# A change to a kernel

A Trainium2 kernel in Tile for eight cores. Each change is traced through the code before it is run; then its result is given, and at the end why.

## The inputs

From the reference program:

~~~python
kernel_name = 'mk_conv_seq_d2_conv_nchw64_06bdce'
~~~

The reference program's inputs, by name, type and shape, before any split over the cores:

~~~text
x: bfloat16 [16, 64, 64, 64]
L0_conv_wq: bfloat16 [64, 64, 1, 1]
L0_conv_q_gamma: bfloat16 [64]
L0_conv_q_beta: bfloat16 [64]
L0_conv_q_mean: bfloat16 [64]
L0_conv_q_var: bfloat16 [64]
L0_conv_wk: bfloat16 [64, 64, 3, 3]
L0_conv_k_gamma: bfloat16 [64]
L0_conv_k_beta: bfloat16 [64]
L0_conv_k_mean: bfloat16 [64]
L0_conv_k_var: bfloat16 [64]
L0_conv_wv: bfloat16 [64, 64, 1, 1]
L0_conv_v_gamma: bfloat16 [64]
L0_conv_v_beta: bfloat16 [64]
L0_conv_v_mean: bfloat16 [64]
L0_conv_v_var: bfloat16 [64]
L0_conv_pos_h: bfloat16 [64, 3, 1]
L0_conv_pos_w: bfloat16 [64, 1, 3]
L0_conv_o_gamma: bfloat16 [64]
L0_conv_o_beta: bfloat16 [64]
L0_conv_o_mean: bfloat16 [64]
L0_conv_o_var: bfloat16 [64]
L1_conv_Wg: bfloat16 [32, 64]
L1_conv_bg: bfloat16 [32]
L1_conv_Wt: bfloat16 [32, 64]
L1_conv_bt: bfloat16 [32]
L1_conv_Wp: bfloat16 [32, 64]
L1_conv_bp: bfloat16 [32]
L1_conv_Ww: bfloat16 [64, 32]
L1_conv_bw: bfloat16 [64]
~~~

## The kernel

This version passes the check below.

~~~python
import ml_dtypes
import numpy as np
import concourse.bass as bass
import concourse.tile as tile
from concourse import mybir
BF = mybir.dt.bfloat16
F32 = mybir.dt.float32
I32 = mybir.dt.int32
ACT = mybir.ActivationFunctionType
ALU = mybir.AluOpType
AX = mybir.AxisListType
EPS = 1e-5
BOUND = 60.0
def input_shard_spec():
    return {"x": (("core_a", "core_b", "hbm"), None, None, None)}
POOL_PV = (2, 5, 8, 7)
def _consts():
    ident = np.eye(128, dtype=np.float32)
    p = np.arange(128)
    ih = np.arange(16)
    m16 = ((p[:, None] // 64 == ih[None, :] // 8) & ((p[:, None] % 64) // 8 == ih[None, :] % 8)).astype(np.float32)
    sab = np.zeros((128, 2, 32), np.float32)
    sab[:, 0, :16] = m16
    sab[:, 1, 16:] = m16
    dsel = np.zeros((128, 2), np.float32)
    dsel[32, 0] = 1.0
    dsel[96, 1] = 1.0
    blk = np.zeros((128, 2), np.float32)
    blk[:64, 0] = 1.0
    blk[64:, 1] = 1.0
    ones = np.zeros((128, 128), np.float32)
    ones[0] = 1.0
    return np.concatenate([ident, -ident, sab.reshape(128, 64), dsel, blk, ones], axis=1)
def kernel(tc, ins, outs):
    nc = tc.nc
    out = outs[0]
    g = {k.replace("L0_conv_", "").replace("L1_conv_", ""): v for k, v in ins.items()}
    cst_np = _consts()
    NCST = cst_np.shape[1]
    cst_d = nc.inline_tensor(cst_np.astype(ml_dtypes.bfloat16), name="consts")
    with (
        tc.sbuf_pool(name="cst", bufs=1) as cp,
        tc.sbuf_pool(name="big", bufs=1) as bp,
        tc.sbuf_pool(name="work", bufs=2) as wp,
        tc.sbuf_pool(name="pp", bufs=4) as ppool,
        tc.tile_pool(name="dr", bufs=1, space=bass.MemoryType.DRAM) as dp,
        nc.allow_low_precision(reason="bf16 attention weights"),
    ):
        xd = [bp.tile([128, 64, 64], BF, name=f"xd{i}") for i in range(2)]
        cst = cp.tile([128, NCST], BF, name="cst")
        wk_n = cp.tile([64, 64, 9], BF, name="wk_n")
        wqv_n = cp.tile([64, 2, 64], BF, name="wqv_n")
        par = cp.tile([32, 128], BF, name="par")
        wl = cp.tile([96, 64], BF, name="wl")
        wwn = cp.tile([64, 128], BF, name="wwn")
        nc.vector.memset(par[:], 0.0)
        nc.vector.memset(wwn[:], 0.0)
        names = [n + s for n in "kqvo" for s in ("_var", "_gamma", "_beta", "_mean")]
        def pload(eng, r, src, rep, n):
            eng.dma_start(
                out=par[r : r + 1, :].rearrange("p (r c) -> p r c", r=rep)[:, :, 0:n],
                in_=src.unsqueeze(0).unsqueeze(0).broadcast_to([1, rep, n]),
            )
        def xload(eng, i, lo, r0, r1):
            s = g["x"][i]
            if lo == 0:
                eng.dma_start(out=xd[i][0:64, r0:r1, :], in_=s[:, r0:r1, :])
            else:
                r1 = min(r1, 63)
                eng.dma_start(out=xd[i][64:128, r0:r1, :], in_=s[:, r0 + 1 : r1 + 1, :])
        nc.sync.dma_start(out=wk_n[:], in_=g["wk"].rearrange("o i a b -> o i (a b)"))
        nc.scalar.dma_start(out=cst[:], in_=cst_d[:, :])
        for r, nm in enumerate(names):
            pload(nc.gpsimd if r % 8 >= 5 else (nc.sync if r % 2 else nc.scalar), r, g[nm][:], 2, 64)
        for k, nm in enumerate(("pos_h", "pos_w")):
            for r in range(2):
                (nc.sync if r else nc.scalar).dma_start(out=par[18 + 3 * k : 21 + 3 * k, 64 * r : 64 * r + 64], in_=g[nm].rearrange("c a b -> (a b) c"))
        pload(nc.gpsimd, 16, g["bt"][:], 4, 32)
        pload(nc.gpsimd, 17, g["bw"][:], 2, 64)
        pload(nc.gpsimd, 24, g["bg"][:], 2, 32)
        for i in range(2):
            for lo in range(2):
                xload(nc.sync if lo else nc.scalar, i, lo, 0, 16)
        for k, nm in enumerate(("wq", "wv")):
            nc.scalar.dma_start(out=wqv_n[:, k, :], in_=g[nm].rearrange("o i a b -> o (i a b)"))
        for i in range(2):
            for lo in range(2):
                xload(nc.sync, i, lo, 16, 64)
        for k, nm in enumerate(("Wt", "Wp", "Wg")):
            nc.sync.dma_start(out=wl[32 * k : 32 * k + 32, :], in_=g[nm][:, :])
        nc.sync.dma_start(out=wwn[:, 0:32], in_=g["Ww"][:, :])
        ident = cst[:, 0:128]
        nident = cst[:, 128:256]
        sab = cst[:, 256:320].rearrange("p (a k) -> p a k", a=2)
        dsel = cst[:, 320:322]
        blk = cst[:, 322:324]
        ones = cst[0:1, 324:452]
        wc = cp.tile([128, 8, 64], BF, name="wc")
        wsc = cp.tile([64, 11, 64], BF, name="wsc")
        nc.vector.memset(wc[64:128, 3:8, :], 0.0)
        for i in range(2):
            nc.vector.memset(xd[i][64:128, 63, :], 0.0)
        kE = bp.tile([128, 66, 66], BF, name="kE")
        vE = bp.tile([128, 66, 66], BF, name="vE")
        vO = bp.tile([128, 66, 64], BF, name="vO")
        for t in (kE, vE):
            nc.vector.memset(t[:, 0, :], 0.0)
            nc.vector.memset(t[:, 65, :], 0.0)
            nc.vector.memset(t[:, 1:65, 0:1], 0.0)
            nc.vector.memset(t[:, 1:65, 65:66], 0.0)
        nc.vector.memset(vO[:, 0, :], 0.0)
        nc.vector.memset(vO[:, 65, :], 0.0)
        q = [bp.tile([128, 512], BF, name=f"q{c}") for c in range(8)]
        xm = [bp.tile([128, 512], BF, name=f"xm{c}") for c in range(8)]
        tha = bp.tile([128, 4096], BF, name="tha")
        fia = bp.tile([128, 4096], BF, name="fia")
        gta = bp.tile([128, 32, 2, 64], BF, name="gta")
        ysl = bp.tile([128, 4096], BF, name="ysl")
        wpr = cp.tile([128, 4, 128], BF, name="wpr")
        nc.vector.memset(wpr[:], 0.0)
        nc.vector.memset(gta[:, :, :, 32:64], 0.0)
        nc.vector.memset(gta[:, :, :, 32:33], 1.0)
        th = [tha[:, 512 * c : 512 * c + 512] for c in range(8)]
        fi = [fia[:, 512 * c : 512 * c + 512] for c in range(8)]
        gt = [gta[:, 4 * c : 4 * c + 4] for c in range(8)]
        with tc.psum_pool(name="ps", bufs=1) as psp:
            cnt = {"l0": 0, "f1": 0, "f2": 0, "acc": 0}
            st = {}
            def bank(b, shape, dtype, name):
                return psp.tile(shape, dtype, name=name, tag=f"{name}_{b}", offset=2048 * b)
            def l0t(shape, dtype, name):
                cnt["l0"] += 1
                return bank(cnt["l0"] % 2, shape, dtype, name)
            def mm2(o, w, rhs, start, stop):
                for h in range(2):
                    s = slice(64 * h, 64 * h + 64)
                    nc.tensor.matmul(o[s], w[:, s], rhs, start=start, stop=stop, skip_group_check=True)
            order = [(1, 0), (2, 0), (1, 1), (2, 1), (1, 2), (2, 2), (0, 0), (0, 1), (0, 2)]
            for n, (a, b) in enumerate(order):
                nc.vector.tensor_copy(wsc[:, n, :], wk_n[:, :, 3 * a + b])
            wtp = l0t([128, 8, 64], BF, "wtp")
            for k in range(3):
                nc.tensor.transpose(wtp[:, k, :], wsc[:, 2 * k : 2 * k + 2].rearrange("p a b -> p (a b)"), ident[:64, :64])
            for k in range(3):
                nc.tensor.transpose(wtp[0:64, 3 + k, :], wsc[:, 6 + k, :], ident[:64, :64])
            for k in range(2):
                nc.tensor.transpose(wtp[0:64, 6 + k, :], wqv_n[:, k, :], ident[:64, :64])
            nc.vector.tensor_copy(wc[:, 0:3, :], wtp[:, 0:3, :])
            nc.vector.tensor_copy(wc[0:64, 3:8, :], wtp[0:64, 3:8, :])
            prm_ps = l0t([128, 32], BF, "prm_ps")
            nc.tensor.transpose(prm_ps[:], par[:], ident[:32, :32])
            prm = cp.tile([128, 32], F32, name="prm")
            nc.vector.tensor_copy(prm[:], prm_ps[:])
            pv4 = prm[:, 0:16].rearrange("p (n s) -> p n s", s=4)
            inv = cp.tile([128, 4], F32, name="inv")
            bia = cp.tile([128, 4], F32, name="bia")
            half = cp.tile([128, 4], F32, name="half")
            nc.vector.memset(half[:], -0.5)
            nc.vector.tensor_scalar(inv[:], pv4[:, :, 0], EPS, None, ALU.add)
            nc.gpsimd.tensor_tensor(inv[:], inv[:], half[:], ALU.pow)
            nc.vector.tensor_tensor(inv[:], inv[:], pv4[:, :, 1], ALU.mult)
            nc.vector.tensor_tensor(bia[:], inv[:], pv4[:, :, 3], ALU.mult)
            nc.vector.tensor_tensor(bia[:], pv4[:, :, 2], bia[:], ALU.subtract)
            nc.vector.tensor_tensor(inv[:, 2:3], inv[:, 2:3], inv[:, 3:4], ALU.mult)
            nc.vector.tensor_tensor(bia[:, 2:3], bia[:, 2:3], inv[:, 3:4], ALU.mult)
            pos = cp.tile([128, 3, 3], F32, name="pos")
            nc.vector.tensor_tensor(pos[:], prm[:, 18:21].unsqueeze(2).broadcast_to([128, 3, 3]), prm[:, 21:24].unsqueeze(1).broadcast_to([128, 3, 3]), ALU.add)
            pos9 = pos[:].rearrange("p a b -> p (a b)")
            bth = cp.tile([128, 1], F32, name="bth")
            bwv = cp.tile([128, 1], F32, name="bwv")
            bgc = cp.tile([128, 1], BF, name="bgc")
            wld = cp.tile([96, 2, 64], BF, name="wld")
            wtT, wpT, wgT, wwT = (wpr[:, k, :] for k in range(4))
            def projw():
                nc.vector.tensor_scalar(bth[:], prm[:, 16:17], 0.5, None, ALU.mult)
                nc.vector.tensor_copy(wld[:], wl[:].unsqueeze(1).broadcast_to([96, 2, 64]))
                nc.vector.tensor_copy(wwn[:, 64:96], wwn[:, 0:32])
                tp = l0t([128, 8, 64], BF, "tp")
                tpf = tp[:].rearrange("p a b -> p (a b)")
                nc.tensor.transpose(tpf[:, 0:96], wld[:].rearrange("p r c -> p (r c)"), ident[:96, :96])
                nc.tensor.transpose(tpf[:, 128:192], wwn[:], ident[:64, :64])
                for i in range(2):
                    sl = slice(64 * i, 64 * i + 64)
                    for k in range(2):
                        nc.vector.tensor_scalar(
                            wpr[sl, k, sl].rearrange("p (r d) -> p r d", r=2),
                            tpf[sl, 32 * k : 32 * k + 32].unsqueeze(1).broadcast_to([64, 2, 32]),
                            0.5 if k == 0 else 1.0, None, ALU.mult,
                        )
                    nc.vector.tensor_copy(wpr[sl, 2, 32 * i : 32 * i + 32], tpf[sl, 64:96])
                    nc.vector.tensor_copy(wpr[sl, 3, sl], tpf[sl, 128:192])
                nc.vector.tensor_copy(bgc[:], prm[:, 24:25])
                bps = l0t([128, 1], F32, "bps")
                nc.tensor.matmul(bps[:], wwT, bgc[:], start=True, stop=True)
                nc.vector.tensor_tensor(bwv[:], bps[:], prm[:, 17:18], ALU.add)
            def convk(c, part):
                r0 = 8 * c
                if part == 0:
                    st["kp"] = l0t([128, 8, 64], F32, "kp")
                kp = st["kp"]
                taps = [(1, 1), (1, 0), (1, 2), (0, 0), (0, 1), (0, 2)]
                for n, (a, b) in list(enumerate(taps))[3 * part : 3 + 3 * part]:
                    widx = b if a == 1 else 3 + b
                    lo = r0 if a == 1 else r0 - 1
                    o0 = max(0, -lo)
                    c0, c1 = (1, 64) if b == 0 else ((0, 63) if b == 2 else (0, 64))
                    for i in range(2):
                        nc.tensor.matmul(
                            kp[64 * i : 64 * i + 64, o0:8, c0:c1], wc[:, widx, :], xd[i][:, lo + o0 : lo + 8, c0 + b - 1 : c1 + b - 1],
                            start=(n == 0), stop=(n == 5), skip_group_check=True,
                        )
            def convk_ev(c, act):
                r0 = 8 * c
                o = kE[:, r0 + 1 : r0 + 9, 1:65]
                if act:
                    nc.scalar.activation(o, st["kp"][:], ACT.Identity, bias=bia[:, 0:1], scale=inv[:, 0:1])
                else:
                    nc.vector.tensor_scalar(o, st["kp"][:], inv[:, 0:1], bia[:, 0:1], ALU.mult, ALU.add)
            def conv1(c, widx, name):
                t = l0t([128, 8, 64], F32, name)
                for i in range(2):
                    nc.tensor.matmul(t[64 * i : 64 * i + 64], wc[:, widx, :], xd[i][:, 8 * c : 8 * c + 8, :], start=True, stop=True, skip_group_check=True)
                return t
            def convq(c):
                qp = conv1(c, 6, "qp")
                nc.scalar.activation(q[c][:].rearrange("p (h w) -> p h w", w=64), qp[:], ACT.Relu, bias=bia[:, 1:2], scale=inv[:, 1:2])
            def convv(c, act):
                r0 = 8 * c
                vp = conv1(c, 7, "vp")
                vd = vE[:, r0 + 1 : r0 + 9, 1:65]
                if act:
                    nc.scalar.activation(vd, vp[:], ACT.Identity, bias=bia[:, 2:3], scale=inv[:, 2:3])
                else:
                    nc.vector.tensor_scalar(vd, vp[:], inv[:, 2:3], bia[:, 2:3], ALU.mult, ALU.add)
                nc.gpsimd.tensor_copy(vO[:, r0 + 1 : r0 + 9, :], vE[:, r0 + 1 : r0 + 9, 1:65])
            def kpos(c):
                r0 = 8 * c
                st["qk", c] = kq = wp.tile([128, 9, 8, 64], BF, name="kq")
                for t in range(9):
                    dy, dx = divmod(t, 3)
                    nc.vector.tensor_scalar(kq[:, t], kE[:, r0 + dy : r0 + dy + 8, dx : dx + 64], 0.0, pos9[:, t : t + 1], ALU.max, ALU.add)
            def qkp(c):
                kq = st["qk", c][:].rearrange("p t h w -> p t (h w)")
                nc.vector.tensor_tensor(kq, kq, q[c][:].unsqueeze(1).broadcast_to([128, 9, 512]), ALU.mult)
            def logits(c):
                kq = st["qk", c]
                lA = l0t([128, 5, 64], F32, "lA")
                lB = l0t([128, 5, 64], F32, "lB")
                for o, t0, t1 in ((lA, 0, 5), (lB, 5, 9)):
                    for b in range(2):
                        for r in range(4):
                            nc.tensor.matmul(
                                o[32 * r : 32 * r + 32, 0 : t1 - t0, :], sab[:, b, :], kq[:, t0:t1, 2 * r + b, :],
                                start=(b == 0), stop=(b == 1), skip_group_check=True, tile_position=(0, 32 * r),
                            )
                st["lg", c] = lA, lB
                mx = wp.tile([128, 2, 64], F32, name="mx")
                nm = wp.tile([128, 64], BF, name="nm")
                nc.vector.tensor_reduce(mx[:, 0, :], lA[:].rearrange("p t n -> p n t"), AX.X, ALU.max)
                nc.vector.tensor_reduce(mx[:, 1, :], lB[:, 0:4].rearrange("p t n -> p n t"), AX.X, ALU.max)
                nc.vector.tensor_tensor(nm[:], mx[:, 0, :], mx[:, 1, :], ALU.max)
                st["nm", c] = nm
            def submax(c):
                lA, lB = st["lg", c]
                nm = st["nm", c]
                for o, n in ((lA, 5), (lB, 4)):
                    mm2(o[:, 0:n], nident, nm[:].unsqueeze(1).broadcast_to([128, n, 64]), False, True)
                P = wp.tile([128, 9, 64], BF, name="P")
                nc.scalar.activation(P[:, 0:5, :], lA[:], ACT.Exp)
                nc.scalar.activation(P[:, 5:9, :], lB[:, 0:4], ACT.Exp)
                st["P", c] = P
            def dens(c):
                P = st["P", c]
                den = st["lg", c][1][:, 4, :]
                for t in range(9):
                    mm2(den, ident, P[:, t, :], t == 0, t == 8)
                rd = wp.tile([128, 64], BF, name="rd")
                nc.vector.reciprocal(rd[:], den)
                nc.vector.tensor_tensor(P[:], P[:], rd[:].unsqueeze(1).broadcast_to([128, 9, 64]), ALU.mult)
                pd = dp.tile([128, 576], BF, name=f"pd{c}")
                nc.sync.dma_start(out=pd[:], in_=P[:].rearrange("p t n -> p (t n)"))
                st["ab", c] = ab = wp.tile([128, 8, 9, 64], BF, name="ab")
                abf = ab[:].rearrange("(g k) s t n -> k g s (t n)", k=8)
                for k in range(8):
                    nc.sync.dma_start(out=abf[k], in_=pd[:].rearrange("(s g) f -> g s f", g=16))
            def vwin(E, r0, dx, dy0, ndy):
                src, c0 = (vO, 0) if dx == 1 else (vE, dx)
                v = src[:, r0 + dy0 : r0 + dy0 + 8, c0 : c0 + 64]
                rs = v.ap[1][0]
                return bass.AP(v.tensor, v.offset, [list(v.ap[0]), [rs, ndy], [rs, 8], [1, 64]])
            def abv(c, dx, d0, nd):
                a = st["ab", c][:].rearrange("p s (a b) n -> p b a s n", b=3)
                return a[:, dx, d0 : d0 + nd]
            def pvp(c):
                for t in POOL_PV:
                    dy, dx = divmod(t, 3)
                    w = abv(c, dx, dy, 1)
                    nc.gpsimd.tensor_tensor(w, vwin(None, 8 * c, dx, dy, 1), w, ALU.mult)
            def pvd(c, dx):
                dys = [dy for dy in range(3) if dy * 3 + dx not in POOL_PV]
                if not dys:
                    return
                w = abv(c, dx, dys[0], len(dys))
                nc.vector.tensor_tensor(w, vwin(None, 8 * c, dx, dys[0], len(dys)), w, ALU.mult)
            sord = [t for t in (0, 3, 6, 1, 4, 7, 2, 5, 8) if t not in POOL_PV] + list(POOL_PV)
            def sig(c, part):
                if part == 0:
                    st["sm"] = l0t([128, 8, 64], F32, "sm")
                for n, t in list(enumerate(sord))[3 * part : 3 + 3 * part]:
                    mm2(st["sm"], ident, st["ab", c][:, :, t, :], n == 0, n == 8)
            def xout(c):
                nc.vector.tensor_scalar(xm[c][:].rearrange("p (h w) -> p h w", w=64), st["sm"][:], bia[:, 3:4], 0.0, ALU.add, ALU.max)
            def pth(c):
                tps = l0t([128, 512], F32, "tps")
                mm2(tps, wtT, xm[c][:], True, True)
                nc.vector.tensor_scalar(th[c], tps[:], bth[:], None, ALU.add)
            def pfi(c):
                fps = l0t([128, 512], F32, "fps")
                mm2(fps, wpT, xm[c][:], True, True)
                nc.vector.tensor_copy(fi[c], fps[:])
            def pgt(c):
                gp = l0t([128, 4, 2, 32], F32, "gp")
                for m in range(4):
                    mm2(gp[:, m].rearrange("p a b -> p (a b)"), xm[c][:, 128 * m : 128 * m + 128], wgT[:, 0:64], True, True)
                nc.vector.tensor_copy(gt[c][:, :, :, 0:32], gp[:])
            acc = {}
            pend = []
            def qk1(o, j, mt, i):
                s = slice(64 * i, 64 * i + 64)
                nc.tensor.matmul(o, fia[s, 128 * mt : 128 * mt + 128], th[j][s, :], start=True, stop=True)
            def av(u):
                j, mt, ps = u
                for i in range(2):
                    nc.tensor.matmul(
                        acc[j][64 * i : 64 * i + 64, :], gta[:, mt, i, :], ps[i],
                        start=(mt == 0), stop=(mt == 31), skip_group_check=True,
                    )
            def unit(j, mt, wide):
                if j not in acc:
                    acc[j] = bank(2 + (j if j < 3 else (j + 1) % 2), [128, 512], F32, "acc")
                if wide:
                    cnt["f2"] += 1
                    ft = bank(4 + 2 * (cnt["f2"] % 2), [128, 2, 512], F32, "fw")
                    pt = ppool.tile([128, 2, 512], BF, tag="p2", name="pw")
                    for i in range(2):
                        qk1(ft[:, i], j, mt, i)
                    nc.scalar.activation(pt[:], ft[:], ACT.Exp)
                    ps = [pt[:, 0], pt[:, 1]]
                else:
                    fts = []
                    for i in range(2):
                        cnt["f1"] += 1
                        fts.append(bank(5 + cnt["f1"] % 3, [128, 512], F32, "ft"))
                        qk1(fts[i][:], j, mt, i)
                    ps = []
                    for i in range(2):
                        pt = ppool.tile([128, 512], BF, tag=f"p1{i}", name="pt")
                        nc.scalar.activation(pt[:], fts[i][:], ACT.Exp)
                        ps.append(pt[:])
                pend.append((j, mt, ps))
                if len(pend) > 2:
                    av(pend.pop(0))
            def flush():
                while pend:
                    av(pend.pop(0))
            flg = {}
            def guard_sq(c):
                for k, t in enumerate((th, fi)):
                    s = bp.tile([128, 512], BF, name=f"sq{k}_{c}")
                    nc.gpsimd.tensor_tensor(s[:], t[c], t[c], ALU.mult)
                    flg[k, c] = s
            def guard1():
                flg["n"] = nrm = l0t([128, 2, 32, 2], F32, "nrm")
                for c in range(8):
                    for k in range(2):
                        for m in range(4):
                            nc.tensor.matmul(nrm[:, k, 4 * c + m, :], flg[k, c][:, 128 * m : 128 * m + 128], blk, start=True, stop=True)
                flg["x"] = mx4 = cp.tile([128, 2, 2], BF, name="mx4")
                nc.vector.tensor_reduce(mx4[:], nrm[:].rearrange("p k m i -> p k i m"), AX.X, ALU.max)
            def guard2():
                mx4 = flg["x"]
                row = l0t([1, 4, 128], F32, "row")
                for k in range(4):
                    nc.tensor.matmul(row[:, k, :], mx4[:].rearrange("p a b -> p (a b)")[:, k : k + 1], ident, start=True, stop=True)
                r4 = cp.tile([1, 4], F32, name="r4")
                r2 = cp.tile([1, 2], F32, name="r2")
                r1 = cp.tile([1, 1], F32, name="r1")
                flg["b"] = fb = cp.tile([1, 1], BF, name="fb")
                flg["i"] = fli = cp.tile([1, 1], I32, name="fli")
                nc.vector.tensor_reduce(r4[:], row[:], AX.X, ALU.max)
                nc.vector.tensor_tensor(r2[:], r4[:, 0:2], r4[:, 2:4], ALU.mult)
                nc.vector.tensor_scalar(r2[:], r2[:], BOUND * BOUND, None, ALU.is_le)
                nc.vector.tensor_tensor(r1[:], r2[:, 0:1], r2[:, 1:2], ALU.mult)
                nc.vector.tensor_scalar(fli[:], r1[:], -1.0, 1.0, ALU.mult, ALU.add)
                nc.vector.tensor_scalar(fb[:], r1[:], -1.0, 1.0, ALU.mult, ALU.add)
            def guard3():
                bc = l0t([128, 1], F32, "bc")
                nc.tensor.matmul(bc[:], ones, flg["b"][:], start=True, stop=True)
                flg["m"] = msk = cp.tile([128, 1], I32, name="msk")
                nc.vector.tensor_copy(msk[:], bc[:])
                flg["r"] = nc.values_load(flg["i"][0:1, 0:1], min_val=0, max_val=1)
            def slow():
                fs = [bank(b, [128, 512], F32, f"sf{b}") for b in range(2)]
                mxs = cp.tile([128, 8], F32, name="mxs")
                mxr = cp.tile([128, 4], BF, name="mxr")
                ngr = cp.tile([1, 512], BF, name="ngr")
                psl = cp.tile([128, 512], BF, name="psl")
                thj = cp.tile([128, 512], BF, name="thj")
                with tc.If(flg["r"] > 0, preferred_fallthrough_block=False):
                    with tc.For_i(0, 8) as j:
                        nc.vector.tensor_copy(thj[:], tha[:, bass.ds(j * 512, 512)])
                        for i in range(2):
                            s = slice(64 * i, 64 * i + 64)
                            for nb in range(4):
                                for mc in range(8):
                                    f = fs[mc % 2]
                                    nc.tensor.matmul(f[:], thj[s, 128 * nb : 128 * nb + 128], fia[s, 512 * mc : 512 * mc + 512], start=True, stop=True)
                                    nc.vector.tensor_reduce(mxs[:, mc : mc + 1], f[:], AX.X, ALU.max)
                                nc.vector.tensor_reduce(mxr[:, nb : nb + 1], mxs[:], AX.X, ALU.max)
                            for nb in range(4):
                                nc.tensor.matmul(fs[0][0:1, 128 * nb : 128 * nb + 128], mxr[:, nb : nb + 1], nident, start=True, stop=True)
                            nc.vector.tensor_copy(ngr[:], fs[0][0:1, :])
                            for mt in range(32):
                                nc.tensor.matmul(fs[0][:], fia[s, 128 * mt : 128 * mt + 128], thj[s, :], start=True, stop=False)
                                nc.tensor.matmul(fs[0][:], ones, ngr[:], start=False, stop=True)
                                nc.scalar.activation(psl[:], fs[0][:], ACT.Exp)
                                nc.tensor.matmul(fs[1][s, :], gta[:, mt, i, :], psl[:], start=(mt == 0), stop=(mt == 31), skip_group_check=True)
                        nc.vector.tensor_copy(ysl[:, bass.ds(j * 512, 512)], fs[1][:])
            def epi_pieces(j):
                s_ = {}
                def e1():
                    s_["Y"] = bp.tile([128, 512], BF, name=f"Y{j}")
                    nc.vector.tensor_copy(s_["Y"][:], acc[j][:])
                def e2():
                    Y = s_["Y"]
                    nc.vector.copy_predicated(Y[:], flg["m"][:].broadcast_to([128, 512]), ysl[:, 512 * j : 512 * j + 512])
                    dps = l0t([128, 4, 2], F32, "dps")
                    wps = l0t([128, 4, 128], F32, "wps")
                    for m in range(4):
                        nc.tensor.matmul(dps[:, m, :], Y[:, 128 * m : 128 * m + 128], dsel, start=True, stop=True)
                        nc.tensor.matmul(wps[:, m, :], Y[:, 128 * m : 128 * m + 128], wwT, start=True, stop=True)
                    rec = wp.tile([128, 4, 2], F32, name="rec")
                    nc.vector.reciprocal(rec[:], dps[:])
                    s_["yT"] = yT = wp.tile([128, 4, 2, 64], BF, name="yT")
                    nc.vector.tensor_tensor(yT[:], wps[:].rearrange("p m (i o) -> p m i o", i=2), rec[:].unsqueeze(3).broadcast_to([128, 4, 2, 64]), ALU.mult)
                def e3():
                    yT = s_["yT"]
                    fin = l0t([128, 512], F32, "fin")
                    nc.tensor.matmul(fin[:], ident, xm[j][:], start=True, stop=False)
                    for m in range(4):
                        nc.tensor.matmul(fin[:, 128 * m : 128 * m + 128], yT[:, m].rearrange("p i o -> p (i o)"), ident, start=False, stop=(m == 3))
                    yo = wp.tile([128, 512], BF, name="yo")
                    nc.vector.tensor_scalar(yo[:], fin[:], bwv[:, 0:1], None, ALU.add)
                    every = wp.tile([128, 8, 512], BF, name="every")
                    with tc.collective(replica_groups=[list(range(8))], shared_outs=[every[:]], sems=1) as cc:
                        (recv,) = cc.sems
                        cc.remote_dma_broadcast_einops(every[:], yo[:], remote_sem=recv, repeat="R p f -> S p R f")
                        cc.wait_inc(recv, 16, acquire=[every[:]])
                    nc.sync.dma_start(
                        out=out.rearrange("(r i) c h w -> (i c) r (h w)", i=2)[:, :, 512 * j : 512 * j + 512], in_=every[:]
                    )
                return [e1, e2, e3]
            E = mybir.EngineType
            with tc.manual_schedule(engines={E.PE, E.Activation, E.DVE, E.Pool}):
                queue = []
                def u():
                    if queue:
                        j, mt = queue.pop(0)
                        unit(j, mt, False)
                for n in range(-2, 8):
                    cv, lo, pv = n + 2, n + 1, n
                    hc, hl, hp = (0 <= z < 8 for z in (cv, lo, pv))
                    early = n < 1
                    u()
                    if hp:
                        pvp(pv)
                    if hc:
                        convk(cv, 0)
                        convk(cv, 1)
                        convk_ev(cv, early)
                    u()
                    if hl:
                        kpos(lo)
                    if hc:
                        convq(cv)
                    u()
                    if hc:
                        convv(cv, early)
                    if hl:
                        qkp(lo)
                    u()
                    if n == -1:
                        projw()
                    if hp:
                        pvd(pv, 0)
                    u()
                    if hl:
                        logits(lo)
                    u()
                    if hl:
                        submax(lo)
                    if hp:
                        pvd(pv, 1)
                    u()
                    if hl:
                        dens(lo)
                    u()
                    if hp:
                        sig(pv, 0)
                    u()
                    if hp:
                        sig(pv, 1)
                    u()
                    if hp:
                        sig(pv, 2)
                        xout(pv)
                    u()
                    if hp:
                        pth(pv)
                    u()
                    if hp:
                        pfi(pv)
                        pgt(pv)
                    u()
                    if hp:
                        js = range(min(pv, 2) + 1)
                        for j in js:
                            for c in ([pv] if j < pv or pv > 2 else range(pv + 1)):
                                queue += [(j, 4 * c + m) for m in range(4)]
                while queue:
                    u()
                flush()
                eps = [epi_pieces(j) for j in range(3)]
                for e in (eps[2], eps[0], eps[1]):
                    e.pop(0)()
                nc.gpsimd.memset(ysl[:], 0.0)
                for c in range(8):
                    guard_sq(c)
                todo = []
                step = 0
                for j in range(3, 8):
                    for mt in range(32):
                        unit(j, mt, True)
                        step += 1
                        if step in (26, 30, 34):
                            (guard1, guard2, guard3)[(step - 26) // 4]()
                        if step == 44:
                            slow()
                            todo = eps[0] + eps[1] + eps[2] + todo
                        if step >= 44 and step % 2 and todo:
                            todo.pop(0)()
                    if j < 7:
                        ep = epi_pieces(j)
                        if step < 44:
                            ep.pop(0)()
                        todo += ep
                flush()
                for e in epi_pieces(7):
                    todo.append(e)
                while todo:
                    todo.pop(0)()
~~~

## The check

Each version is built for the chip and then run in the instruction-level simulator with its race detector on. The run must end, and the outputs must be finite and agree with the reference within bounds. A version can fail by a data race, a semaphore race, a deadlock, NaN or inf, wrong values, a read of memory that it has not written, or a refusal by the build. The simulator fills memory that was never written with NaN and refuses most reads of bytes that still belong to an earlier tile. Tile gives a tile its slot at its first write; tiles of one tag take their slots in the order in which the code first writes them, while other ready work may be reordered; a deadlock over slots is found when the kernel is built.

## Change 1, to the kernel above

~~~diff
--- before.py
+++ after.py
@@ -53,12 +53,17 @@
         par = cp.tile([32, 128], BF, name="par")
         wl = cp.tile([96, 64], BF, name="wl")
         wwn = cp.tile([64, 128], BF, name="wwn")
+        prx = cp.tile([32, 128], BF, name="prx")
+        warm = cp.tile([1, 8], F32, name="warm")
         nc.vector.memset(par[:], 0.0)
+        nc.vector.memset(prx[:], 0.0)
         nc.vector.memset(wwn[:], 0.0)
+        nc.vector.memset(warm[:], 0.0)
+        nc.scalar.activation(warm[:], warm[:], ACT.Exp)
         names = [n + s for n in "kqvo" for s in ("_var", "_gamma", "_beta", "_mean")]
-        def pload(eng, r, src, rep, n):
+        def pload(eng, dst, r, src, rep, n):
             eng.dma_start(
-                out=par[r : r + 1, :].rearrange("p (r c) -> p r c", r=rep)[:, :, 0:n],
+                out=dst[r : r + 1, :].rearrange("p (r c) -> p r c", r=rep)[:, :, 0:n],
                 in_=src.unsqueeze(0).unsqueeze(0).broadcast_to([1, rep, n]),
             )
         def xload(eng, i, lo, r0, r1):
@@ -70,25 +75,28 @@
                 eng.dma_start(out=xd[i][64:128, r0:r1, :], in_=s[:, r0 + 1 : r1 + 1, :])
         nc.sync.dma_start(out=wk_n[:], in_=g["wk"].rearrange("o i a b -> o i (a b)"))
         nc.scalar.dma_start(out=cst[:], in_=cst_d[:, :])
-        for r, nm in enumerate(names):
-            pload(nc.gpsimd if r % 8 >= 5 else (nc.sync if r % 2 else nc.scalar), r, g[nm][:], 2, 64)
-        for k, nm in enumerate(("pos_h", "pos_w")):
-            for r in range(2):
-                (nc.sync if r else nc.scalar).dma_start(out=par[18 + 3 * k : 21 + 3 * k, 64 * r : 64 * r + 64], in_=g[nm].rearrange("c a b -> (a b) c"))
-        pload(nc.gpsimd, 16, g["bt"][:], 4, 32)
-        pload(nc.gpsimd, 17, g["bw"][:], 2, 64)
-        pload(nc.gpsimd, 24, g["bg"][:], 2, 32)
         for i in range(2):
             for lo in range(2):
                 xload(nc.sync if lo else nc.scalar, i, lo, 0, 16)
         for k, nm in enumerate(("wq", "wv")):
-            nc.scalar.dma_start(out=wqv_n[:, k, :], in_=g[nm].rearrange("o i a b -> o (i a b)"))
+            (nc.sync if k else nc.scalar).dma_start(out=wqv_n[:, k, :], in_=g[nm].rearrange("o i a b -> o (i a b)"))
+        for r, nm in enumerate(names):
+            pload(nc.gpsimd if r >= 8 else (nc.sync if r % 2 else nc.scalar), par, r, g[nm][:], 2, 64)
+        for k, nm in enumerate(("pos_h", "pos_w")):
+            for r in range(2):
+                nc.gpsimd.dma_start(out=prx[3 * k : 3 + 3 * k, 64 * r : 64 * r + 64], in_=g[nm].rearrange("c a b -> (a b) c"))
+        pload(nc.gpsimd, prx, 6, g["bt"][:], 4, 32)
+        pload(nc.gpsimd, prx, 7, g["bw"][:], 2, 64)
+        pload(nc.gpsimd, prx, 8, g["bg"][:], 2, 32)
         for i in range(2):
             for lo in range(2):
-                xload(nc.sync, i, lo, 16, 64)
+                xload(nc.sync, i, lo, 16, 32)
         for k, nm in enumerate(("Wt", "Wp", "Wg")):
             nc.sync.dma_start(out=wl[32 * k : 32 * k + 32, :], in_=g[nm][:, :])
         nc.sync.dma_start(out=wwn[:, 0:32], in_=g["Ww"][:, :])
+        for i in range(2):
+            for lo in range(2):
+                xload(nc.sync, i, lo, 32, 64)
         ident = cst[:, 0:128]
         nident = cst[:, 128:256]
         sab = cst[:, 256:320].rearrange("p (a k) -> p a k", a=2)
@@ -148,9 +156,10 @@
             nc.vector.tensor_copy(wc[:, 0:3, :], wtp[:, 0:3, :])
             nc.vector.tensor_copy(wc[0:64, 3:8, :], wtp[0:64, 3:8, :])
             prm_ps = l0t([128, 32], BF, "prm_ps")
+            prm = cp.tile([128, 32], F32, name="prm")
             nc.tensor.transpose(prm_ps[:], par[:], ident[:32, :32])
-            prm = cp.tile([128, 32], F32, name="prm")
             nc.vector.tensor_copy(prm[:], prm_ps[:])
+            prm2 = cp.tile([128, 32], F32, name="prm2")
             pv4 = prm[:, 0:16].rearrange("p (n s) -> p n s", s=4)
             inv = cp.tile([128, 4], F32, name="inv")
             bia = cp.tile([128, 4], F32, name="bia")
@@ -164,15 +173,19 @@
             nc.vector.tensor_tensor(inv[:, 2:3], inv[:, 2:3], inv[:, 3:4], ALU.mult)
             nc.vector.tensor_tensor(bia[:, 2:3], bia[:, 2:3], inv[:, 3:4], ALU.mult)
             pos = cp.tile([128, 3, 3], F32, name="pos")
-            nc.vector.tensor_tensor(pos[:], prm[:, 18:21].unsqueeze(2).broadcast_to([128, 3, 3]), prm[:, 21:24].unsqueeze(1).broadcast_to([128, 3, 3]), ALU.add)
             pos9 = pos[:].rearrange("p a b -> p (a b)")
+            def posw():
+                px_ps = l0t([128, 32], BF, "px_ps")
+                nc.tensor.transpose(px_ps[:], prx[:], ident[:32, :32])
+                nc.vector.tensor_copy(prm2[:], px_ps[:])
+                nc.vector.tensor_tensor(pos[:], prm2[:, 0:3].unsqueeze(2).broadcast_to([128, 3, 3]), prm2[:, 3:6].unsqueeze(1).broadcast_to([128, 3, 3]), ALU.add)
             bth = cp.tile([128, 1], F32, name="bth")
             bwv = cp.tile([128, 1], F32, name="bwv")
             bgc = cp.tile([128, 1], BF, name="bgc")
             wld = cp.tile([96, 2, 64], BF, name="wld")
             wtT, wpT, wgT, wwT = (wpr[:, k, :] for k in range(4))
             def projw():
-                nc.vector.tensor_scalar(bth[:], prm[:, 16:17], 0.5, None, ALU.mult)
+                nc.vector.tensor_scalar(bth[:], prm2[:, 6:7], 0.5, None, ALU.mult)
                 nc.vector.tensor_copy(wld[:], wl[:].unsqueeze(1).broadcast_to([96, 2, 64]))
                 nc.vector.tensor_copy(wwn[:, 64:96], wwn[:, 0:32])
                 tp = l0t([128, 8, 64], BF, "tp")
@@ -189,10 +202,10 @@
                         )
                     nc.vector.tensor_copy(wpr[sl, 2, 32 * i : 32 * i + 32], tpf[sl, 64:96])
                     nc.vector.tensor_copy(wpr[sl, 3, sl], tpf[sl, 128:192])
-                nc.vector.tensor_copy(bgc[:], prm[:, 24:25])
+                nc.vector.tensor_copy(bgc[:], prm2[:, 8:9])
                 bps = l0t([128, 1], F32, "bps")
                 nc.tensor.matmul(bps[:], wwT, bgc[:], start=True, stop=True)
-                nc.vector.tensor_tensor(bwv[:], bps[:], prm[:, 17:18], ALU.add)
+                nc.vector.tensor_tensor(bwv[:], bps[:], prm2[:, 7:8], ALU.add)
             def convk(c, part):
                 r0 = 8 * c
                 if part == 0:
@@ -282,7 +295,7 @@
                 st["ab", c] = ab = wp.tile([128, 8, 9, 64], BF, name="ab")
                 abf = ab[:].rearrange("(g k) s t n -> k g s (t n)", k=8)
                 for k in range(8):
-                    nc.sync.dma_start(out=abf[k], in_=pd[:].rearrange("(s g) f -> g s f", g=16))
+                    (nc.gpsimd if c < 2 and k % 2 else nc.sync).dma_start(out=abf[k], in_=pd[:].rearrange("(s g) f -> g s f", g=16))
             def vwin(E, r0, dx, dy0, ndy):
                 src, c0 = (vO, 0) if dx == 1 else (vE, dx)
                 v = src[:, r0 + dy0 : r0 + dy0 + 8, c0 : c0 + 64]
@@ -296,24 +309,31 @@
                     dy, dx = divmod(t, 3)
                     w = abv(c, dx, dy, 1)
                     nc.gpsimd.tensor_tensor(w, vwin(None, 8 * c, dx, dy, 1), w, ALU.mult)
+                for t in POOL_PV[2:]:
+                    ab = st["ab", c]
+                    o = POOL_PV[POOL_PV.index(t) - 2]
+                    nc.gpsimd.tensor_tensor(ab[:, :, o, :], ab[:, :, o, :], ab[:, :, t, :], ALU.add)
             def pvd(c, dx):
                 dys = [dy for dy in range(3) if dy * 3 + dx not in POOL_PV]
                 if not dys:
                     return
                 w = abv(c, dx, dys[0], len(dys))
                 nc.vector.tensor_tensor(w, vwin(None, 8 * c, dx, dys[0], len(dys)), w, ALU.mult)
-            sord = [t for t in (0, 3, 6, 1, 4, 7, 2, 5, 8) if t not in POOL_PV] + list(POOL_PV)
+            sord = [t for t in (0, 3, 6, 1, 4, 7, 2, 5, 8) if t not in POOL_PV] + list(POOL_PV[:2])
             def sig(c, part):
                 if part == 0:
                     st["sm"] = l0t([128, 8, 64], F32, "sm")
-                for n, t in list(enumerate(sord))[3 * part : 3 + 3 * part]:
-                    mm2(st["sm"], ident, st["ab", c][:, :, t, :], n == 0, n == 8)
+                for n, t in list(enumerate(sord))[3 * part : 3 + 3 * part + part]:
+                    mm2(st["sm"], ident, st["ab", c][:, :, t, :], n == 0, n == len(sord) - 1)
             def xout(c):
                 nc.vector.tensor_scalar(xm[c][:].rearrange("p (h w) -> p h w", w=64), st["sm"][:], bia[:, 3:4], 0.0, ALU.add, ALU.max)
             def pth(c):
                 tps = l0t([128, 512], F32, "tps")
                 mm2(tps, wtT, xm[c][:], True, True)
-                nc.vector.tensor_scalar(th[c], tps[:], bth[:], None, ALU.add)
+                if c == 0:
+                    nc.scalar.activation(th[c], tps[:], ACT.Identity, bias=bth[:])
+                else:
+                    nc.vector.tensor_scalar(th[c], tps[:], bth[:], None, ALU.add)
             def pfi(c):
                 fps = l0t([128, 512], F32, "fps")
                 mm2(fps, wpT, xm[c][:], True, True)
@@ -401,31 +421,46 @@
                 flg["r"] = nc.values_load(flg["i"][0:1, 0:1], min_val=0, max_val=1)
             def slow():
                 fs = [bank(b, [128, 512], F32, f"sf{b}") for b in range(2)]
-                mxs = cp.tile([128, 8], F32, name="mxs")
-                mxr = cp.tile([128, 4], BF, name="mxr")
+                mxs = cp.tile([128, 2, 4], F32, name="mxs")
+                mxa = cp.tile([128, 2, 4], F32, name="mxa")
+                mxr = cp.tile([128, 2, 4], BF, name="mxr")
                 ngr = cp.tile([1, 512], BF, name="ngr")
                 psl = cp.tile([128, 512], BF, name="psl")
                 thj = cp.tile([128, 512], BF, name="thj")
-                with tc.If(flg["r"] > 0, preferred_fallthrough_block=False):
+                fch = cp.tile([128, 512], BF, name="fch")
+                gch = cp.tile([128, 4, 2, 64], BF, name="gch")
+                yac = cp.tile([128, 512], F32, name="yac")
+                gflat = gta[:].rearrange("p m i d -> p (m i d)")
+                with tc.If(flg["r"] > 0):
                     with tc.For_i(0, 8) as j:
                         nc.vector.tensor_copy(thj[:], tha[:, bass.ds(j * 512, 512)])
-                        for i in range(2):
-                            s = slice(64 * i, 64 * i + 64)
-                            for nb in range(4):
-                                for mc in range(8):
-                                    f = fs[mc % 2]
-                                    nc.tensor.matmul(f[:], thj[s, 128 * nb : 128 * nb + 128], fia[s, 512 * mc : 512 * mc + 512], start=True, stop=True)
-                                    nc.vector.tensor_reduce(mxs[:, mc : mc + 1], f[:], AX.X, ALU.max)
-                                nc.vector.tensor_reduce(mxr[:, nb : nb + 1], mxs[:], AX.X, ALU.max)
-                            for nb in range(4):
-                                nc.tensor.matmul(fs[0][0:1, 128 * nb : 128 * nb + 128], mxr[:, nb : nb + 1], nident, start=True, stop=True)
-                            nc.vector.tensor_copy(ngr[:], fs[0][0:1, :])
-                            for mt in range(32):
-                                nc.tensor.matmul(fs[0][:], fia[s, 128 * mt : 128 * mt + 128], thj[s, :], start=True, stop=False)
-                                nc.tensor.matmul(fs[0][:], ones, ngr[:], start=False, stop=True)
-                                nc.scalar.activation(psl[:], fs[0][:], ACT.Exp)
-                                nc.tensor.matmul(fs[1][s, :], gta[:, mt, i, :], psl[:], start=(mt == 0), stop=(mt == 31), skip_group_check=True)
-                        nc.vector.tensor_copy(ysl[:, bass.ds(j * 512, 512)], fs[1][:])
+                        nc.vector.memset(mxa[:], -3.0e38)
+                        nc.vector.memset(yac[:], 0.0)
+                        with tc.For_i(0, 8) as c:
+                            nc.vector.tensor_copy(fch[:], fia[:, bass.ds(c * 512, 512)])
+                            for i in range(2):
+                                s = slice(64 * i, 64 * i + 64)
+                                for nb in range(4):
+                                    f = fs[nb % 2]
+                                    nc.tensor.matmul(f[:], thj[s, 128 * nb : 128 * nb + 128], fch[s, :], start=True, stop=True)
+                                    nc.vector.tensor_reduce(mxs[:, i, nb : nb + 1], f[:], AX.X, ALU.max)
+                            nc.vector.tensor_tensor(mxa[:], mxa[:], mxs[:], ALU.max)
+                        nc.vector.tensor_copy(mxr[:], mxa[:])
+                        with tc.For_i(0, 8) as c:
+                            nc.vector.tensor_copy(fch[:], fia[:, bass.ds(c * 512, 512)])
+                            nc.vector.tensor_copy(gch[:].rearrange("p m i d -> p (m i d)"), gflat[:, bass.ds(c * 512, 512)])
+                            for i in range(2):
+                                s = slice(64 * i, 64 * i + 64)
+                                for nb in range(4):
+                                    nc.tensor.matmul(fs[0][0:1, 128 * nb : 128 * nb + 128], mxr[:, i, nb : nb + 1], nident, start=True, stop=True)
+                                nc.vector.tensor_copy(ngr[:], fs[0][0:1, :])
+                                for m in range(4):
+                                    nc.tensor.matmul(fs[0][:], fch[s, 128 * m : 128 * m + 128], thj[s, :], start=True, stop=False)
+                                    nc.tensor.matmul(fs[0][:], ones, ngr[:], start=False, stop=True)
+                                    nc.scalar.activation(psl[:], fs[0][:], ACT.Exp)
+                                    nc.tensor.matmul(fs[1][s, :], gch[:, m, i, :], psl[:], start=(m == 0), stop=(m == 3), skip_group_check=True)
+                            nc.vector.tensor_tensor(yac[:], yac[:], fs[1][:], ALU.add)
+                        nc.vector.tensor_copy(ysl[:, bass.ds(j * 512, 512)], yac[:])
             def epi_pieces(j):
                 s_ = {}
                 def e1():
@@ -467,52 +502,66 @@
                     if queue:
                         j, mt = queue.pop(0)
                         unit(j, mt, False)
-                for n in range(-2, 8):
-                    cv, lo, pv = n + 2, n + 1, n
+                convk(0, 0)
+                convk(0, 1)
+                convk_ev(0, True)
+                convk(1, 0)
+                convk(1, 1)
+                convk_ev(1, False)
+                posw()
+                kpos(0)
+                convq(0)
+                for c in range(2):
+                    if c:
+                        convq(c)
+                    convv(c, True)
+                qkp(0)
+                for n in range(-1, 8):
+                    cv, lo, pv = n + 3, n + 1, n
                     hc, hl, hp = (0 <= z < 8 for z in (cv, lo, pv))
-                    early = n < 1
+                    early = cv <= 3
                     u()
                     if hp:
                         pvp(pv)
+                    if hl and lo:
+                        kpos(lo)
                     if hc:
                         convk(cv, 0)
                         convk(cv, 1)
                         convk_ev(cv, early)
                     u()
-                    if hl:
-                        kpos(lo)
                     if hc:
                         convq(cv)
                     u()
+                    if hl and lo:
+                        qkp(lo)
                     if hc:
                         convv(cv, early)
-                    if hl:
-                        qkp(lo)
                     u()
                     if n == -1:
                         projw()
-                    if hp:
-                        pvd(pv, 0)
                     u()
                     if hl:
                         logits(lo)
+                    if hp and n > 0:
+                        pvd(pv, 0)
                     u()
                     if hl:
                         submax(lo)
-                    if hp:
+                    if hp and n > 0:
                         pvd(pv, 1)
                     u()
                     if hl:
                         dens(lo)
+                    if hp and n == 0:
+                        pvd(pv, 0)
+                        pvd(pv, 1)
                     u()
                     if hp:
                         sig(pv, 0)
                     u()
                     if hp:
                         sig(pv, 1)
-                    u()
-                    if hp:
-                        sig(pv, 2)
                         xout(pv)
                     u()
                     if hp:
@@ -520,6 +569,8 @@
                     u()
                     if hp:
                         pfi(pv)
+                    u()
+                    if hp:
                         pgt(pv)
                     u()
                     if hp:
~~~

### Trace

1. Hunks in order.
 - New `prx` [32,128] bf16, `warm` [1,8] fp32; memsets; an in-place Exp on `warm`; `pload` gains `dst`.
 - Loads reordered; pos and bt/bw/bg go to `prx` rows 0-8; `xd` rows 16-64 are split at 32.
 - `prm2`, `posw()` with PSUM tag `px_ps`; `projw` reads `prm2` columns 6, 7, 8.
 - `dens`: odd `k` DMAs on gpsimd for `c < 2`.
 - `pvp`: two Pool adds; `sord` of 7; `sig` in two parts; `pth(0)` on ScalarE.
 - `slow()`: nested chunk loops; `fch`, `gch`, `yac`, `mxa` added; `mxs`, `mxr` reshaped; the If loses one argument.
 - Main order: convolutions 0 and 1 in a prologue, `range(-1, 8)`, `cv = n + 3`, `pvd` and `u()` moved.

2. Warm-up. `nc.vector.memset(warm[:], 0.0)` writes all eight elements before `activation(warm, warm, ACT.Exp)`. Same tile, tracked accesses, result finite and never used. Operands are SBUF fp32, legal on ScalarE.

3. `prx` rows. Are all 32 rows written before the transpose? `memset(prx)` covers them, then pos_h goes to 0:3, pos_w to 3:6, and 6, 7, 8 come from `pload`. After `posw`, `prm2[:, 0:3]` and `[:, 3:6]` feed `pos`, column 6 is bt, 7 bw, 8 bg. `par` now holds only rows 0..15 and zeros; the remaining readers of `prm` use `prm[:, 0:16]`. The renamed reads all match.

4. Who writes `prm2` and `pos` first? `posw()` stands before `kpos(0)`, and `projw()` runs at n=-1, later than both. `px_ps` is [128,32] bf16 with a bf16 input, the form of `prm_ps`. Closed by the call order.

5. `xd` coverage. For lo=1, (16,32) copies source 17:33 to 16:32; (32,64) becomes r1=63, source 33:64 to 32:63; row 63 is memset. For lo=0 rows 0:16, 16:32, 32:64 are contiguous. `convk(1)` reads rows up to 15, `convk(2)` rows 15..23, all written.

6. Convolution order. `kpos(c)` reads kE rows 8c..8c+9, so it needs convk c-1, c and c+1. `kpos(0)`: 0 and 1 are in the prologue. n=0: `kpos(1)` needs convk(2), done at n=-1. n=3: `kpos(4)` needs convk(5), done at n=2. n=6: `kpos(7)` needs row 65, memset. `convq(lo)`: q0 and q1 come from the prologue, q2 from n=-1, before `qkp(2)` at n=1. Rows are in time.

7. vE and vO. `pvp(0)` at n=0 reads rows 0..9, needing convv(0) and convv(1), both in the prologue. `pvp(3)` needs convv(4), from n=1. Later convv calls write only rows beyond those read. Nothing is read unwritten.

8. Pool sums. `POOL_PV` is (2,5,8,7). For t=8, `index` 2 gives o=2; for t=7, index 3 gives o=5. So 2+=8 and 5+=7, after the four multiplications. `sord` becomes 0,3,6,1,4,2,5. Part 0 takes [0:3], part 1 [3:7]; start at n=0, stop at n=6. `pvd(c,0)` scales 0,3,6 and `pvd(c,1)` scales 1,4. All nine products appear once. Could one Pool op read stale bytes from another? The Trainium skill warns about a different Q7 core's partitions; here each partition reads itself, and Tile also tracks `ab`. The extra bf16 rounding is of the order already accepted for the products.

9. Is every `pvd` before `sig`? For n=0 both follow `dens(1)`, ahead of `sig(0,0)`. For n>0 they follow `logits` and `submax`. At n=7 `hl` is false, but `hp and n > 0` still runs them. Complete.

10. PSUM banks 0 and 1. `lA` and `lB` take both at `logits`, and `lB` holds its bank until the den read in `dens`. Between them stand only `u()` (banks 2 to 7), `submax` and `pvd`, no `l0t`. `sm` spans `sig(0)` and `sig(1)` with one `u()` between. `kp` is evacuated right after its two parts, and the prologue keeps that order. No crossed allocation.

11. Slots of `wp`, two each. `kq(2)` at n=1 needs `kq(0)` free; its last reader is `logits(0)` at n=-1. `ab(2)`, written at `dens(2)` in n=1, needs `ab(0)` free; its last reader is `sig(0,1)` at n=0. `ab(1)` and `ab(0)` coexist in two slots.

12. Can the Pool DMAs stall a cycle? At n=-1 Pool issues the `ab(0)` DMAs after `pd0` is written from P, which depends on DVE and PE work already earlier in program order. At n=0 `pvp(0)` waits for `ab(0)`, then the copy of convv(3), then the `ab(1)` DMAs. Each wait points backwards. `abf[k]` has 16 partitions through dim 0 and no cast, legal on gpsimd.

13. `pth(0)`: input `tps` in PSUM, output bf16 SBUF, bias `bth` [128,1] fp32 from `projw`. Same value as the vector add.

14. Unit order. The queue is filled after `pgt(pv)`, so `th`, `fi` and `gt` exist before any unit of that chunk; `mt` still runs 0..31 per j. The added `u()` between `pfi` and `pgt` pops only older entries.

15. SBUF in bytes per partition, padded to 32. `cst` pool: 7808 small and weight tiles + 5×1024 (`ngr`, `psl`, `thj`, `fch`, `gch`) + 2048 (`yac`) = 14976. `big`: xd 16384 + kE and vE 17472 + vO 8448 + q, xm, tha, fia, gta, ysl 49152 + sq 16384 + Y 8192 = 116032. `work`: 2×30624 = 61248. `pp`: 16384. Sum 208640 against about 208 KiB, about 4,200 spare. Growth is 4544. It fits, though closely.

16. `slow()`. `mxs[:, i, nb]` is written for all eight cells before `mxa` takes the max; `mxa` and `yac` are memset each j. `gflat` slices of 512 equal 4×2×64, matching `gch`. The group on `fs[1][s]` starts at m=0, stops at m=3, then is added to `yac`; the two halves lie in different quadrants, so a start does not clear the other. `ngr` is refilled for each i. Same max for all chunks, so sums combine exactly. Operands share base partition `s`.

17. Is nesting a build problem? `fs` and `fch` are first written in one inner loop and used in its sibling. How slots are held across sibling loops is not in the printed lines; the earlier version already first wrote `thj` and `fs` inside a loop inside the If. `ysl` is memset beforehand, so a skipped block leaves finite data.

18. Weighing. No ordering or coverage fault was found. The riskiest new access is the Pool add into `ab` planes 2 and 5, closed by `sord` ending in `list(POOL_PV[:2])`; the tight space and the nested loops are the residual doubt. The forecast is a pass.

Verdict before the run: it passes the check (chance of passing: 82 in 100).

### Result

The version passed the check.

## Why change 1 passed

A near version deadlocked:

~~~text
concourse.bass_interp.DeadlockException: Deadlock detected!
Tile qp_268 (needed by I-269, InstMatmult from kernel.py::234) is waiting for a slot of tag 'qp_0' of pool 'ps' (bufs=1); live tiles on the bytes of that tag's free slots: prm_ps_231.
If tiles on the same bytes must be live at the same time, give one of them other bytes, for example with offset= or a larger ring window.
Core 0, ins I-270, InstMatmult from kernel.py::234 deadlocked waiting for instruction I-269, InstMatmult from kernel.py::234 to start in instruction I-270
Core 0, ins I-271, InstActivation from kernel.py::238 deadlocked waiting for instruction I-269, InstMatmult from kernel.py::234 to complete in instruction I-271
[cut]
~~~

From that version to this one (the hunks that bear on the fault; one other is left out):

~~~diff
--- before.py
+++ after.py
@@ -156,8 +156,8 @@
             nc.vector.tensor_copy(wc[:, 0:3, :], wtp[:, 0:3, :])
             nc.vector.tensor_copy(wc[0:64, 3:8, :], wtp[0:64, 3:8, :])
-            prm_ps = l0t([128, 2, 32], BF, "prm_ps")
+            prm_ps = l0t([128, 32], BF, "prm_ps")
             prm = cp.tile([128, 32], F32, name="prm")
-            nc.tensor.transpose(prm_ps[:, 0], par[:], ident[:32, :32])
-            nc.vector.tensor_copy(prm[:], prm_ps[:, 0])
+            nc.tensor.transpose(prm_ps[:], par[:], ident[:32, :32])
+            nc.vector.tensor_copy(prm[:], prm_ps[:])
             prm2 = cp.tile([128, 32], F32, name="prm2")
             pv4 = prm[:, 0:16].rearrange("p (n s) -> p n s", s=4)
@@ -176,6 +176,7 @@
             pos9 = pos[:].rearrange("p a b -> p (a b)")
             def posw():
-                nc.tensor.transpose(prm_ps[:, 1], prx[:], ident[:32, :32])
-                nc.vector.tensor_copy(prm2[:], prm_ps[:, 1])
+                px_ps = l0t([128, 32], BF, "px_ps")
+                nc.tensor.transpose(px_ps[:], prx[:], ident[:32, :32])
+                nc.vector.tensor_copy(prm2[:], px_ps[:])
                 nc.vector.tensor_tensor(pos[:], prm2[:, 0:3].unsqueeze(2).broadcast_to([128, 3, 3]), prm2[:, 3:6].unsqueeze(1).broadcast_to([128, 3, 3]), ALU.add)
             bth = cp.tile([128, 1], F32, name="bth")
@@ -502,6 +503,19 @@
                         j, mt = queue.pop(0)
                         unit(j, mt, False)
-                posw_done = []
-                for n in range(-3, 8):
+                convk(0, 0)
+                convk(0, 1)
+                convk_ev(0, True)
+                convk(1, 0)
+                convk(1, 1)
+                convk_ev(1, False)
+                posw()
+                kpos(0)
+                convq(0)
+                for c in range(2):
+                    if c:
+                        convq(c)
+                    convv(c, True)
+                qkp(0)
+                for n in range(-1, 8):
                     cv, lo, pv = n + 3, n + 1, n
                     hc, hl, hp = (0 <= z < 8 for z in (cv, lo, pv))
@@ -510,7 +524,5 @@
                     if hp:
                         pvp(pv)
-                    if hl:
-                        if lo == 0:
-                            posw()
+                    if hl and lo:
                         kpos(lo)
                     if hc:
~~~

The tight place is the life of the parameter transpose's PSUM tile. `l0t` alternates two bank offsets and the engines follow written order under `manual_schedule`, so a tile still awaiting a use stops the next tile on its bank.

Counting `l0t` calls here: `wtp` takes bank 1, `prm_ps` 0, `kp` of `convk(0)` 1, `kp` of `convk(1)` 0, `px_ps` 1, `qp` of `convq(0)` 0. `prm_ps` ends at `nc.vector.tensor_copy(prm[:], prm_ps[:])`. `px_ps = l0t([128, 32], BF, "px_ps")` gives `posw()` its own tile, and that tile's bank is freed by `convk_ev(0, True)`.

The near version kept `prm_ps[:, 1]` for `posw()`, which ran only when `lo == 0`, at n=-1. At n=-3 `convk(0)` took bank 1 and `convq(0)` bank 0, where `prm_ps` was still live. The message names this pair: `qp_268` needs tag `qp_0` and `prm_ps_231` is live. The matmul stood ahead of the transpose that could end `prm_ps`.

The rule comes from the message and the code. The early `posw()` alone would likely not suffice: with the shared tile, `convk(1)` would want bank 0 first (not run).

On a chip. No chip run of this version is shown, and a pass in the simulator leaves that open.

The trace in hindsight. The forecast was right. Step 10 comes nearest the deciding point: it checks banks 0 and 1 for `lA`, `lB`, `sm` and `kp`, but not the release of `prm_ps` before `convk(1)`. Step 4 treats `px_ps` only by shape and call order, and step 18 puts the main risk in the Pool add. So the real risk was covered only in part.

The space sum recounts to 208640 of about 212,800 bytes, about 4,200 spare.

Step 17 rests on unseen slot handling across sibling loops; the pass settles that the build accepts it, and also the space doubt of step 15. Whether the run entered the `slow()` branch is not printed.

To carry over. When a PSUM tile from an alternating bank counter gains a second, later use under a fixed schedule, count the allocations in between and check that none needs its bank before that use.
